# A change to a kernel

A Trainium2 kernel in raw Bass for eight cores. Each change is traced through the code before it is run; then its result is given, and at the end why.

## The inputs

From the reference program:

~~~python
kernel_name = 'mk_sandwich_d1_jaxref_1024_826f98'
def setup_inputs(seed: int = 0):
    np.random.seed(seed)
    _w = jnp.asarray
    def _L0_attn_setup():
        import math
        import jax, jax.numpy as jnp
        import numpy as np
        N_HEAD = 16
        STEP_DIM = 4
        def _make_mask(T):
            m = jnp.tril(jnp.ones((T, T), dtype=jnp.float32))
            cols = jnp.arange(T)
            keep_col = cols % STEP_DIM != STEP_DIM - 1
            return m * keep_col[None, :].astype(jnp.float32)
        key = jax.random.key(seed)
        ks = jax.random.split(key, 9)
        B, T, C = (2, 2048, 1024)
        s = 1.0 / math.sqrt(C)
        return {'x': jax.random.normal(ks[0], (B, T, C), dtype=jnp.float32), 'Wq': jax.random.normal(ks[1], (C, C), dtype=jnp.float32) * s, 'bq': jnp.zeros((C,), dtype=jnp.float32), 'Wk': jax.random.normal(ks[2], (C, C), dtype=jnp.float32) * s, 'bk': jnp.zeros((C,), dtype=jnp.float32), 'Wv': jax.random.normal(ks[3], (C, C), dtype=jnp.float32) * s, 'bv': jnp.zeros((C,), dtype=jnp.float32), 'Wp': jax.random.normal(ks[4], (C, C), dtype=jnp.float32) * s, 'bp': jnp.zeros((C,), dtype=jnp.float32)}
    _L0_attn_in = _L0_attn_setup()
    def _L0_ffn_setup():
        import jax, jax.numpy as jnp
        import numpy as np
        NUM_OPS, B, T, D = (8, 8, 512, 1024)
        key = jax.random.key(seed)
        k1, k2, k3, k4 = jax.random.split(key, 4)
        x = jax.random.normal(k1, (B, T, D), dtype=jnp.float32)
        W = jax.random.normal(k2, (NUM_OPS, D, D), dtype=jnp.float32) * 0.02
        b = jnp.zeros((NUM_OPS, D), dtype=jnp.float32)
        logits = 0.001 * jax.random.normal(k3, (NUM_OPS,), dtype=jnp.float32)
        u = jax.random.uniform(k4, (NUM_OPS,), dtype=jnp.float32, minval=1e-06, maxval=1.0 - 1e-06)
        return {'x': x, 'W': W, 'b': b, 'logits': logits, 'u': u}
    _L0_ffn_in = _L0_ffn_setup()
    _d = {
        "L0_attn_x": _L0_attn_in["x"],
        "L0_attn_Wq": _L0_attn_in["Wq"],
        "L0_attn_bq": _L0_attn_in["bq"],
        "L0_attn_Wk": _L0_attn_in["Wk"],
        "L0_attn_bk": _L0_attn_in["bk"],
        "L0_attn_Wv": _L0_attn_in["Wv"],
        "L0_attn_bv": _L0_attn_in["bv"],
        "L0_attn_Wp": _L0_attn_in["Wp"],
        "L0_attn_bp": _L0_attn_in["bp"],
        "L0_ffn_W": _L0_ffn_in["W"],
        "L0_ffn_b": _L0_ffn_in["b"],
        "L0_ffn_logits": _L0_ffn_in["logits"],
        "L0_ffn_u": _L0_ffn_in["u"],
    }
    _x0 = _d["L0_attn_x"]
    _d["L0_attn_x"] = jax.random.normal(jax.random.fold_in(jax.random.key(seed), 1), (4, 4096, 1024), dtype=_x0.dtype)
    del _x0
    return _d
~~~

## The kernel

This version passes the check below. Parts that the changes do not touch are left out, as marked.

~~~python
import numpy as np
import ml_dtypes
import concourse.bass as bass
import concourse.mybir as mybir
from concourse.bass_utils import run_bass_kernel_spmd
from concourse.bass_core_rust import IndirectOffsetOnAxis
F32 = mybir.dt.float32
BF16 = mybir.dt.bfloat16
I32 = mybir.dt.int32
AF = mybir.ActivationFunctionType
ALU = mybir.AluOpType
AX = mybir.AxisListType
B, T, C, H, D = 4, 4096, 1024, 16, 64
KT = 3072
TQ = 2048
NT = 4
EPS = 1e-5
SBUF_LOW = 2176
SBUF_HIGH = 229368
LOG8 = float(np.log(8.0))
BAND = 86
N0 = [0, 84, 170, 256, 340, 426]
DIAG = [[0], [1], [2, 5], [3, 4]]
def host_masks(r):
    m = np.zeros((128, 6, BAND), dtype=np.float32)
    for j in range(6):
        key = 128 * j + np.arange(128)
        pos = 4 * (key // 3) + key % 3
        query = 2 * (N0[j] + np.arange(BAND)) + r
        m[:, j, :] = pos[:, None] <= query[None, :]
    return np.ascontiguousarray(m.reshape(128, 6 * BAND))
def steps_of(t):
    full = [[(c, 0, 512, 0)] for c in range(6 * t)]
    diag = []
    for js in DIAG:
        off, parts = 0, []
        for j in js:
            parts.append((6 * t + j, N0[j], 512 - N0[j], off))
            off += 512 - N0[j]
        diag.append(parts)
    return full + diag
STEPS = []
FIRST, LAST = [], []
# ... lines 44 to 48 left out
NP = len(STEPS) // 2
BASE = [FIRST[8 * t] for t in range(NT)]
COUNT = [LAST[8 * t + 7] + 1 - FIRST[8 * t] for t in range(NT)]
TAIL = [12, 13, 14, 15]
def masked(s):
    k, parts = STEPS[s]
    return parts[0][0] >= 6 * (k // 8)
def unit_us(u):
    return {"K": 1.32, "Q": 1.73, "V": 1.73, "N": 0.4, "C": 0.2, "O": 1.73, "F": 1.73}[u[0]]
def proj_units(n):
    q = [("Q", n, e) for e in range(8)]
    k0, k1 = [[("K", g, e) for e in range(8)] for g in (2 * n, 2 * n + 1)]
    v0, v1 = [[("V", g, sc, eh) for sc in range(3) for eh in range(2)] for g in (2 * n, 2 * n + 1)]
    k0 = k0[:3] + [("N", "Q", n, 0)] + k0[3:6] + [("N", "Q", n, 1)] + k0[6:]
    v0 = v0[:3] + [("N", "K", 2 * n, 0)] + v0[3:5] + [("N", "K", 2 * n, 1)] + v0[5:]
    v1 = v1[:2] + [("N", "K", 2 * n + 1, 0)] + v1[2:4] + [("N", "K", 2 * n + 1, 1)] + v1[4:] + [("C", n)]
    return q + k0 + v0 + k1 + v1
def lead_units():
    t = [("T", i) for i in range(10)]
    k0, k1 = [[("K", g, e) for e in range(8)] for g in (0, 1)]
    q = [("Q", 0, e) for e in range(8)]
    v0, v1 = [[("V", g, sc, eh) for sc in range(3) for eh in range(2)] for g in (0, 1)]
    nk, nq = [("N", "K", g, h) for g in range(2) for h in range(2)], [("N", "Q", 0, h) for h in range(2)]
    out = t[:3] + k0[:4] + t[3:4] + k0[4:6] + t[4:5] + k0[6:] + t[5:6] + k1[:3] + nk[:1] + k1[3:] + nk[1:2]
    out += v0[:2] + t[6:7] + nk[2:3] + v0[2:4] + t[7:8] + nk[3:] + v0[4:] + t[8:9] + v1[:2] + t[9:]
    out += q + v1[2:3] + nq[:1] + v1[3:4] + nq[1:] + v1[4:5] + [("C", 0)] + v1[5:]
    return out
def post_units():
    o = [[("O", s, eh) for eh in range(2)] for s in range(16)]
    f = [[("F", s, eh) for eh in range(2)] for s in range(16)]
    mid = o[0] + o[1]
    for s in range(2, 12):
        mid += o[s] + f[s - 2]
    mid += f[10] + f[11]
    return mid
# ... lines 84 to 96 left out
def whole(u):
    return (u, 0, 8 if u[0] in "KQVOF" else 1)
def step_us(s):
    return sum(w for _, _, w, _ in STEPS[s][1]) / 512
# ... lines 101 to 113 left out
def token_tiles():
    def kv(g):
        return [("kv", 384 * g + 128 * i, g % 2, 128 * i) for i in range(3)]
    def qt(n):
        return [("q", 512 * n + 128 * i, 2, 128 * i) for i in range(4)]
    out = kv(0) + kv(1) + qt(0)
    for n in range(1, 4):
        out += qt(n) + kv(2 * n) + kv(2 * n + 1)
    return out
TILES = token_tiles()
Q_TILE = [6, 10, 20, 30]
KV_TILE = [0, 3, 14, 17, 24, 27, 34, 37]
# ... lines 126 to 170 left out
        elif u[0] in "KQ":
# ... lines 172 to 242 left out
        by, late = (sp, 1.35) if k < 31 else (act, 1.0)
# ... lines 244 to 274 left out
PE_Q, DVE_Q, ACT_Q, POOL_Q, SP_Q = make_order()
def numbers(queue, *kinds):
    out = {}
    for _, kind, key in queue:
        if kind in kinds:
            out[key] = len(out) + 1
    return out
UNITS = [part[0] for _, kind, part in PE_Q if kind == "unit" and part[1] == 0]
UNIT_N = {u: i + 1 for i, u in enumerate(UNITS)}
LEAD = len(lead_units()) - 10
def bank_number(u):
    return (UNIT_N[u] - 1) % (4 if UNIT_N[u] <= LEAD else 2)
def banks_before():
    last, out = {}, {}
    for u in UNITS:
        if bank_number(u) in last:
            out[u] = last[bank_number(u)]
        last[bank_number(u)] = u
    return out
BEFORE = banks_before()
EVD_N = numbers(DVE_Q, "evict")
EVA_N = numbers(ACT_Q, "evict")
SQ_N = numbers(DVE_Q, "square")
SQUARES = list(SQ_N)
NORM_N = numbers(DVE_Q, "norm")
MASK_N = numbers(POOL_Q, "mask")
ZADD_N = numbers(DVE_Q, "zadd")
FADD_N = numbers(DVE_Q, "fadd")
BROWS = 16
def build_nc():
    nc = bass.Bass("TRN2", target_bir_lowering=False, dynamic_dma_scratch_size=2048)
    xq_d = nc.dram_tensor("xq", [TQ, C], F32, kind="ExternalInput").ap()
    xkv_d = nc.dram_tensor("xkv", [KT, C], F32, kind="ExternalInput").ap()
    wq_d = nc.dram_tensor("wq", [C, C], F32, kind="ExternalInput").ap()
    wk_d = nc.dram_tensor("wk", [C, C], F32, kind="ExternalInput").ap()
    wv_d = nc.dram_tensor("wv", [C, C], F32, kind="ExternalInput").ap()
    wp_d = nc.dram_tensor("wp", [C, C], F32, kind="ExternalInput").ap()
    bq_d = nc.dram_tensor("bq", [128, 8], F32, kind="ExternalInput").ap()
    bk_d = nc.dram_tensor("bk", [128, 8], F32, kind="ExternalInput").ap()
    bv_d = nc.dram_tensor("bv", [1, C], F32, kind="ExternalInput").ap()
    bp_d = nc.dram_tensor("bp", [1, C], F32, kind="ExternalInput").ap()
    wf_d = nc.dram_tensor("wf", [8 * C, C], F32, kind="ExternalInput").ap()
    bf_d = nc.dram_tensor("bf", [8, C], F32, kind="ExternalInput").ap()
    lu_d = nc.dram_tensor("lu", [1, 16], F32, kind="ExternalInput").ap()
    mk_d = nc.dram_tensor("mk", [128, 6 * BAND], F32, kind="ExternalInput").ap()
    out_d = nc.dram_tensor("out", [TQ, C], F32, kind="ExternalOutput").ap()
    zscr_d = nc.dram_tensor("zscr", [32, C], F32, kind="Internal").ap()
# ... lines 322 to 330 left out
    cf[:, 0:8] = 8 - np.arange(8)[None, :]
    cf[:, 8:16] = 128 * np.arange(8)[None, :] + part[:, None]
    for j in range(8):
        cf[:, 16 + j] = part // 32 == j % 4
# ... lines 335 to 337 left out
    def sb(name, shape, dt):
        size = int(np.prod(shape[1:])) * (2 if dt == BF16 else 4)
        place[name] = top[0]
        top[0] += (size + 31) // 32 * 32
        assert top[0] <= SBUF_HIGH
        return nc.alloc_sbuf_tensor_at(name, shape, dt, offset=place[name])
    def over(name, shape, dt, home, skip=0):
        return nc.alloc_sbuf_tensor_at(name, shape, dt, offset=place[home] + skip)
    Ksb = sb("Ksb", [128, 8, 8, 384], BF16)
    Vsb = sb("Vsb", [128, 24, C], BF16)
    QY = sb("QY", [128, NT, 8, 512], BF16)
    wkb = sb("wkb", [128, 8, C], BF16)
    wqb = sb("wqb", [128, 8, C], BF16)
    wvb = sb("wvb", [128, 8, C], BF16)
    Pr = sb("Pr", [128, 4, 2, 512], BF16)
    fmA = sb("fmA", [128, 8, 384], BF16)
# ... lines 354 to 381 left out
    gsc = sb("gsc", [128, 28], F32)
    gcol = sb("gcol", [128, 8], I32)
    gidx = sb("gidx", [128, 1], I32)
    xs_in = [over(f"xin{i}", [128, C], F32, "Vsb", 18 * 2048 + 4096 * i) for i in range(3)]
    fmQ = over("fmQ", [128, 8, 512], BF16, "Ksb", 6 * 6144)
    xs_lead = xs_in + [over(f"xq{i}", [128, C], F32, "QY", 8192 + 4096 * i) for i in range(6)] + [over("xz", [128, C], F32, "zb")]
    tok = [over(f"tok{i}", [128, C], BF16, "Ksb", 6 * 6144 + 8192 + 2048 * i) for i in range(2)]
    wpb = over("wpb", [128, 8, C], BF16, "wqb")
    wfb = over("wfb", [128, 8, C], BF16, "wkb")
    bpb = over("bpb", [128, C], F32, "wvb")
    bfb = over("bfb", [128, C], F32, "wvb", 4096)
    zf = over("zf", [128, C], F32, "wvb", 8192)
    ff = over("ff", [128, C], F32, "wvb", 12288)
    xr = [over(f"xr{i}", [128, C], F32, "fmA", 4096 * i) for i in range(3)] + [over("xr3", [128, C], F32, "ksq")]
    ln3 = over("ln3", [128, C], BF16, "bvb")
    ln3T = [over("ln3Ta", [128, 8, 128], BF16, "bvb", 2048), ln3Tb]
    brow = [over(f"brow{i}", [128, C], BF16, "QY", 2048 * i) for i in range(2)]
    bsel = over("bsel", [128, 128], BF16, "QY", 4096)
    tst = over("tst", [128, 4, 64], F32, "QY", 4608)
    brest = [over(f"brest{i}", [128, C], F32, "QY", 8192 + 4096 * i) for i in range(2)]
    tfo = [yev, zev, zb]
    ln3t = [ln3, over("ln3t", [128, C], BF16, "wvb", 8192)]
    fm = [fmA, fmB, fmQ]
    sps = [nc.alloc_psum_tensor(f"sps{i}", [128, 2, 512], F32) for i in range(2)]
    yzs = nc.alloc_psum_tensor("yz", [128, 2, 512], F32)
    yps, zps = yzs[:, 0, :], yzs[:, 1, :]
    pjs = nc.alloc_psum_tensor("pj", [128, 2, 512], F32)
    pj = [pjs[:, i, :] for i in range(2)]
    tail_ps = [pjs[:], sps[0][:], sps[1][:], yzs[:]]
    lead_banks = pj + [yps, zps]
    def bank(u):
        return lead_banks[bank_number(u)]
    def sem(name):
        return nc.alloc_semaphore(name=name)
    s_lead = [sem(f"s_lead{i}") for i in range(10)]
    s_tok = [sem(f"s_tok{i}") for i in range(3)]
    s_turnin = sem("s_turnin")
    s_feat = sem("s_feat")
    s_cbf = sem("s_cbf")
    s_const = sem("s_const")
    s_lu = sem("s_lu")
    s_bv = sem("s_bv")
    s_w = {(n, h): sem(f"s_{n}{h}") for n in ("wk", "wq", "wv", "wp") for h in range(2)}
# ... lines 425 to 465 left out
    s_zroot = sem("s_zroot")
    s_x1 = sem("s_x1")
    s_xbn = sem("s_xbn")
    s_xstat = sem("s_xstat")
    s_xlog = sem("s_xlog")
    s_xroot = sem("s_xroot")
    s_ln3 = sem("s_ln3")
    s_turn = [sem(f"s_turn{i}") for i in range(2)]
    s_fadd = sem("s_fadd")
    s_fbn = sem("s_fbn")
# ... lines 476 to 478 left out
    s_fin = sem("s_fin")
    s_done = sem("s_done")
    s_brow = sem("s_brow")
    s_ot = sem("s_ot")
    s_ft = sem("s_ft")
    s_tzbn = sem("s_tzbn")
    s_tzst = sem("s_tzst")
    s_tzlog = sem("s_tzlog")
    s_tzroot = sem("s_tzroot")
    s_tx = sem("s_tx")
    s_txbn = sem("s_txbn")
    s_txst = sem("s_txst")
    s_txlog = sem("s_txlog")
    s_txroot = sem("s_txroot")
    s_tln = sem("s_tln")
    s_tfbn = sem("s_tfbn")
    s_tfst = sem("s_tfst")
    s_tflog = sem("s_tflog")
    s_tfroot = sem("s_tfroot")
    s_tfin = sem("s_tfin")
    s_tscale = sem("s_tscale")
    s_tsum = sem("s_tsum")
    s_tdone = sem("s_tdone")
    s_out = [sem(f"s_out{i}") for i in range(4)]
    def evicted(u):
        if u[0] in "KQV":
            return (s_eva, EVA_N[u]) if u in EVA_N else (s_evd, EVD_N[u])
        if u[0] == "N":
            return s_norm, NORM_N[u]
        if u[0] == "C":
            return s_cmax, u[1] + 1
        return (s_zadd, ZADD_N[u[1:]]) if u[0] == "O" else (s_fadd, FADD_N[u[1:]])
    def fm_view(i):
        _, _, slot, col = TILES[i]
        return fm[slot][:, :, col:col + 128]
    def x_of(i):
        return xs_lead[i] if i < 10 else xs_in[i % 3]
    def turn_bank(i):
        return sps[i % 2][:, (i // 2) % 2, :].bitcast(BF16).rearrange("p (c f) -> p c f", c=8)
    def tensor_engine():
        PE = nc.tensor
        def wait_tiles(first, count):
            if first < 10:
                PE.wait_ge(s_feat, first + count)
            else:
                for i in (first + count - 2, first + count - 1):
                    PE.wait_ge(s_fm[i % 2], 16 * (i // 2 - 4))
        def turnin(i):
            PE.wait_ge(s_apply, i + 1)
            if i >= 4:
                PE.wait_ge(s_feat, i - 3)
            for c in range(8):
                mm = PE.transpose(turn_bank(i)[:, c, :], tok[i % 2][:, 128 * c:128 * c + 128], cbf[:, 160:288])
            mm.then_inc(s_turnin, 1)
        def unit(part):
            u, c0, c1 = part
            n = UNIT_N[u]
            ps = bank(u)
            if u in BEFORE and c0 == 0:
                free_sem, free_n = evicted(BEFORE[u])
                PE.wait_ge(free_sem, free_n)
            if u[0] == "K":
# ... lines 541 to 543 left out
                for c in range(c0, c1):
                    if (g, e) == (0, 0) and c % 4 == 0:
                        PE.wait_ge(s_w["wk", c // 4], 16)
                    mm = PE.matmul(ps[:, 0:384], wkb[:, c, 128 * e:128 * e + 128], fm[g % 2][:, c, :],
                                   start=(c == 0), stop=(c == 7))
            elif u[0] == "Q":
# ... lines 550 to 552 left out
                for c in range(c0, c1):
                    if t == 0 and e == 0 and c % 4 == 0:
                        PE.wait_ge(s_w["wq", c // 4], 16)
                    mm = PE.matmul(ps[:], wqb[:, c, 128 * e:128 * e + 128], fmQ[:, c, :],
                                   start=(c == 0), stop=(c == 7))
            elif u[0] == "V":
                _, g, sc, eh = u
                for c in range(c0, c1):
                    if (g, sc, eh) == (0, 0, 0) and c % 4 == 0:
                        PE.wait_ge(s_w["wv", c // 4], 16)
                    mm = PE.matmul(ps[:], fm[g % 2][:, c, 128 * sc:128 * sc + 128],
                                   wvb[:, c, 512 * eh:512 * eh + 512], start=(c == 0), stop=(c == 7))
            elif u[0] == "N":
                w = 384 if u[1] == "K" else 512
                PE.wait_ge(s_sq, SQ_N[u])
                for j in range(4):
                    mm = PE.matmul(ps[32 * j:32 * j + 32, 0:w], cbf[:, 0:32], ksq[:, w * j:w * j + w],
                                   start=True, stop=True, tile_position=(0, 32 * j))
            elif u[0] == "C":
                PE.wait_ge(s_bnd, 4 * (u[1] + 1))
# ... lines 573 to 583 left out
            else:
                _, s, eh = u
                if eh == 0 and c0 == 0:
                    PE.wait_ge(s_turn[s % 2], 16 * (s // 2 + 1))
                for c in range(c0, c1):
                    if s == 0 and eh == 0:
# ... lines 590 to 592 left out
            if c1 == whole(u)[2]:
                mm.then_inc(s_unit, 1)
        def qk(m):
            for s in (2 * m, 2 * m + 1):
# ... lines 597 to 602 left out
                for c, n0, w, off in parts:
# ... lines 604 to 606 left out
                    mm = PE.matmul(sps[s % 2][:, 1, off:off + w], Ksb[64:128, g, hp, kc:kc + 128],
                                   QY[64:128, t, hp, n0:n0 + w], start=True, stop=True, tile_position=(64, 0))
                mm.then_inc(s_qk, 1)
        def qk_ready(t):
            for u in (("K", 2 * t, 7), ("K", 2 * t + 1, 7), ("Q", t, 7)):
                ev_sem, ev_n = evicted(u)
                PE.wait_ge(ev_sem, ev_n)
# ... lines 614 to 640 left out
        def rowsum(m):
# ... lines 642 to 645 left out
            if first and k < 8:
                for hd in range(2):
                    PE.matmul(zps[64 + 32 * hd:96 + 32 * hd, :], cbf[:, 320:352], Pr[:, 2 * m % 4, hd, :],
                              start=True, stop=False, tile_position=(0, 64 + 32 * hd))
            for i in range(len(STEPS[2 * m][1])):
                for a in range(2):
                    _, n0, w, off = STEPS[2 * m + a][1][i]
                    for hd in range(2):
                        j = 32 * (2 * a + hd)
                        mm = PE.matmul(zps[j:j + 32, n0:n0 + w], cbf[:, 288:320], Pr[:, (2 * m + a) % 4, hd, off:off + w],
                                       start=first and not (a == 1 and k < 8), stop=final and off > 0, tile_position=(0, j))
            mm.then_inc(s_pv, 1)
        def tail_begin(s, eh):
            bank = tail_ps[s - 12][:, eh, :]
            PE.matmul(bank, bsel[:], brow[0][:, 512 * eh:512 * eh + 512], start=True, stop=False)
            for c in range(7):
                PE.matmul(bank, QY[:, 3, c, 128 * (s - 12):128 * (s - 11)],
                          wpb[:, c, 512 * eh:512 * eh + 512], start=False, stop=False)
        def tail_end(s, eh):
            PE.matmul(tail_ps[s - 12][:, eh, :], QY[:, 3, 7, 128 * (s - 12):128 * (s - 11)],
                      wpb[:, 7, 512 * eh:512 * eh + 512], start=False, stop=True).then_inc(s_ot, 1)
        def tail_o(s):
            if s == 12:
# ... lines 669 to 671 left out
                    ev_sem, ev_n = evicted(u)
                    PE.wait_ge(ev_sem, ev_n)
            if s == 13:
                PE.wait_ge(s_exp, 2 * NP - 1)
            if s == 14:
                PE.wait_ge(s_exp, 2 * NP)
            if s == 15:
                PE.wait_ge(s_ycopy, 32)
                PE.wait_ge(s_zcopy, 32)
            tail_begin(s, 0)
            if s < 15:
                tail_begin(s, 1)
            else:
                PE.wait_ge(s_ynorm, 32)
                for r in (12, 13, 14):
                    tail_end(r, 0)
                    tail_end(r, 1)
                tail_end(15, 0)
                tail_begin(15, 1)
                tail_end(15, 1)
        def tail_f(s):
            PE.wait_ge(s_turn[s % 2], 16 * (s // 2 + 1))
            for eh in range(2):
                bank = tail_ps[s - 12][:, eh, :]
                PE.matmul(bank, bsel[:], brow[1][:, 512 * eh:512 * eh + 512], start=True, stop=False)
                for c in range(8):
                    mm = PE.matmul(bank, ln3T[s % 2][:, c, :], wfb[:, c, 512 * eh:512 * eh + 512],
                                   start=False, stop=(c == 7))
                mm.then_inc(s_ft, 1)
        PE.wait_ge(s_cbf, 16)
        for _, kind, key in PE_Q:
            if kind == "unit":
                unit(key)
            elif kind == "turnin":
                turnin(key)
            elif kind == "qk":
                qk(key)
            elif kind == "pv":
                pv(key)
                rowsum(key)
            elif kind == "tailo":
                tail_o(key)
            else:
                tail_f(key)
    def vector_engine():
        V = nc.vector
        def stats(i):
            x, st = x_of(i), lnst[:, i % 2, :]
            if i < 10:
                V.wait_ge(s_lead[i], 16)
            else:
                V.wait_ge(s_tok[i % 3], 16 * ((i - 10) // 3 + 1))
            V.bn_stats(out=st[:, 0:6], in_=x[:, 0:512]).then_inc(s_bn, 1)
            V.bn_stats(out=st[:, 6:12], in_=x[:, 512:1024]).then_inc(s_bn, 1)
            V.wait_ge(s_bn, 2 * i + 2)
            V.bn_aggr(out=st[:, 12:14], in_=st[:, 0:12]).then_inc(s_stat, 1)
        def apply(i):
            st = lnst[:, i % 2, :]
            V.wait_ge(s_rstd, i + 1)
            if i >= 12:
                V.wait_ge(s_fm[i % 2], 16 * (i // 2 - 5))
            elif i >= 2:
                V.wait_ge(s_turnin, i - 1)
            V.tensor_scalar(out=tok[i % 2][:], in0=x_of(i)[:], scalar1=st[:, 12:13], scalar2=st[:, 15:16],
                            op0=ALU.subtract, op1=ALU.mult).then_inc(s_apply, 1)
        def evict(u):
            ps = bank(u)
            V.wait_ge(s_unit, UNIT_N[u])
            if u[0] == "V":
# ... lines 741 to 745 left out
            elif u[0] == "K":
                _, g, e = u
                V.tensor_scalar(out=Ksb[:, g, e, :], in0=ps[:, 0:384], scalar1=bkc[:, e:e + 1], scalar2=None,
                                op0=ALU.add).then_inc(s_evd, 1)
            else:
                _, t, e = u
                V.tensor_scalar(out=QY[:, t, e, :], in0=ps[:], scalar1=bqc[:, e:e + 1], scalar2=None,
                                op0=ALU.add).then_inc(s_evd, 1)
        def square(u):
            _, what, n, half = u
            ev_sem, ev_n = evicted((what, n, 4 * half + 3))
            V.wait_ge(ev_sem, ev_n)
            if SQ_N[u] > 1:
                V.wait_ge(s_unit, UNIT_N[SQUARES[SQ_N[u] - 2]])
            if what == "K":
                src = Ksb[:, n, 4 * half:4 * half + 4, :].rearrange("p e f -> p (e f)")
                V.tensor_tensor(out=ksq[:, 0:1536], in0=src, in1=src, op=ALU.mult).then_inc(s_sq, 1)
            else:
                src = QY[:, n, 4 * half:4 * half + 4, :].rearrange("p e f -> p (e f)")
                V.tensor_tensor(out=ksq[:], in0=src, in1=src, op=ALU.mult).then_inc(s_sq, 1)
        def norm(u):
            _, what, n, half = u
            ps = bank(u)
            V.wait_ge(s_unit, UNIT_N[u])
            if what == "K":
                V.reduce_max(out=nkm[:, half, n:n + 1], in_=ps[:, 0:384], axis=AX.X).then_inc(s_norm, 1)
            else:
                V.reduce_max(out=nqm[:, half:half + 1], in_=ps[:], axis=AX.X).then_inc(s_norm, 1)
        def bound(n):
            V.wait_ge(s_norm, max(NORM_N["N", "K", 2 * n + 1, 1], NORM_N["N", "Q", n, 1]))
            V.reduce_max(out=dgt[:, 0:2], in_=nkm[:, :, 0:2 * n + 2], axis=AX.X).then_inc(s_bnd, 1)
            V.wait_ge(s_bnd, 4 * n + 1)
            V.tensor_tensor(out=dgt[:, 2:4], in0=dgt[:, 0:2], in1=nqm[:], op=ALU.mult).then_inc(s_bnd, 1)
            V.wait_ge(s_bnd, 4 * n + 2)
            for h in range(2):
                V.tensor_scalar(out=prodm[:, 4 * h:4 * h + 4], in0=cfs[:, 16 + 4 * h:20 + 4 * h],
                                scalar1=dgt[:, 2 + h:3 + h], scalar2=None, op0=ALU.mult).then_inc(s_bnd, 1)
        def cmax(n):
            V.wait_ge(s_unit, UNIT_N["C", n])
            V.tensor_scalar(out=cc[:], in0=bank(("C", n))[:, 0:8], scalar1=1e-12, scalar2=None,
                            op0=ALU.max).then_inc(s_cmax, 1)
        def negate(n):
            V.wait_ge(s_croot, n + 1)
            V.tensor_scalar(out=negc[:, 8 * n:8 * n + 8], in0=cc[:], scalar1=0.5, scalar2=-1.0,
                            op0=ALU.add, op1=ALU.mult).then_inc(s_negc, 1)
        def select():
            V.wait_ge(s_gum, 2)
# ... lines 793 to 798 left out
            V.wait_ge(s_sel, 3)
            V.tensor_tensor(out=gsc[:, 0:8], in0=gsc[:, 9:17], in1=cfs[:, 0:8], op=ALU.mult).then_inc(s_sel, 1)
            V.wait_ge(s_sel, 4)
            V.reduce_max(out=gsc[:, 17:18], in_=gsc[:, 0:8], axis=AX.X).then_inc(s_sel, 1)
            V.wait_ge(s_sel, 5)
            V.tensor_scalar(out=gsc[:, 18:19], in0=gsc[:, 17:18], scalar1=-1024.0, scalar2=8192.0,
                            op0=ALU.mult, op1=ALU.add).then_inc(s_sel, 1)
            V.tensor_scalar(out=gidx[:], in0=gsc[:, 17:18], scalar1=-1.0, scalar2=8.0,
                            op0=ALU.mult, op1=ALU.add).then_inc(s_sel, 1)
            V.wait_ge(s_sel, 6)
            V.tensor_scalar(out=gcol[:], in0=cfs[:, 8:16], scalar1=gsc[:, 18:19], scalar2=None,
                            op0=ALU.add).then_inc(s_sel, 1)
        def ycopy(k):
            V.wait_ge(s_pv, LAST[k] + 1)
            if k >= 2:
                V.wait_ge(s_ynorm, k - 1)
            V.tensor_copy(out=yev[:, k % 2, :], in_=yps[:]).then_inc(s_ycopy, 1)
            V.tensor_copy(out=zev[:, k % 2, :], in_=zps[:]).then_inc(s_zcopy, 1)
        def zinv(k):
            V.wait_ge(s_zrow[k % 2], 32 * (k // 2 + 1))
            V.tensor_tensor(out=zi[:, k % 2, 0, :], in0=zr[:, k % 2, 0, :], in1=zr[:, k % 2, 1, :],
                            op=ALU.add).then_inc(s_zsum, 1)
            V.wait_ge(s_zsum, k + 1)
            V.reciprocal(out=zi[:, k % 2, 1, :], in_=zi[:, k % 2, 0, :]).then_inc(s_zinv, 1)
        def ynorm(k):
            t, hp = k // 8, k % 8
            V.wait_ge(s_zback[k % 2], 32 * (k // 2 + 1))
            V.tensor_tensor(out=QY[:, t, hp, :], in0=yev[:, k % 2, :], in1=zb[:, k % 2, :],
                            op=ALU.mult).then_inc(s_ynorm, 1)
        def zadd(key):
            s, eh = key
            u = ("O", s, eh)
            if u == ("O", 0, 0):
                V.wait_ge(s_bp, 16)
            V.wait_ge(s_unit, UNIT_N[u])
            if s > 0:
                V.wait_ge(s_x1, 2 * s - 1)
                V.wait_ge(s_zbn, 2 * s - 1 + eh)
            V.tensor_tensor(out=zf[:, 512 * eh:512 * eh + 512], in0=bank(u),
                            in1=bpb[:, 512 * eh:512 * eh + 512], op=ALU.add).then_inc(s_zadd, 1)
        def zstat(s):
            st = zst[:, s % 2, :]
            for eh in range(2):
                V.wait_ge(s_zadd, ZADD_N[s, eh])
                V.bn_stats(out=st[:, 6 * eh:6 * eh + 6], in_=zf[:, 512 * eh:512 * eh + 512]).then_inc(s_zbn, 1)
            V.wait_ge(s_zbn, 2 * s + 2)
            V.bn_aggr(out=st[:, 12:14], in_=st[:, 0:12]).then_inc(s_zstat, 1)
        def x1(s):
            st, xt = zst[:, s % 2, :], xst[:, s % 2, :]
            V.wait_ge(s_zroot, s + 1)
            V.wait_ge(s_res[s % 4], 16 * (s // 4 + 1))
            V.scalar_tensor_tensor(out=xr[s % 4][:], in0=zf[:], scalar=st[:, 15:16], in1=xr[s % 4][:],
                                   op0=ALU.mult, op1=ALU.add).then_inc(s_x1, 1)
            V.tensor_tensor(out=sml[:, s % 4, 0:1], in0=st[:, 12:13], in1=st[:, 15:16], op=ALU.mult).then_inc(s_x1, 1)
            V.wait_ge(s_x1, 2 * s + 1)
            for eh in range(2):
                V.bn_stats(out=xt[:, 6 * eh:6 * eh + 6], in_=xr[s % 4][:, 512 * eh:512 * eh + 512]).then_inc(s_xbn, 1)
            V.wait_ge(s_xbn, 2 * s + 2)
            V.bn_aggr(out=xt[:, 12:14], in_=xt[:, 0:12]).then_inc(s_xstat, 1)
        def layer3(s):
            xt = xst[:, s % 2, :]
            V.wait_ge(s_xroot, s + 1)
            if s > 0:
                V.wait_ge(s_turn[(s - 1) % 2], 16 * ((s - 1) // 2 + 1))
            V.tensor_scalar(out=ln3[:], in0=xr[s % 4][:], scalar1=xt[:, 12:13], scalar2=xt[:, 15:16],
                            op0=ALU.subtract, op1=ALU.mult).then_inc(s_ln3, 1)
        def fadd(key):
            s, eh = key
            u = ("F", s, eh)
            if u == ("F", 0, 0):
                V.wait_ge(s_bf, 16)
            V.wait_ge(s_unit, UNIT_N[u])
            if s > 0:
                V.wait_ge(s_fin, 2 * s - 1)
            V.tensor_tensor(out=ff[:, 512 * eh:512 * eh + 512], in0=bank(u),
                            in1=bfb[:, 512 * eh:512 * eh + 512], op=ALU.add).then_inc(s_fadd, 1)
        def fstat(s):
            st = fst[:, s % 2, :]
            for eh in range(2):
                V.wait_ge(s_fadd, FADD_N[s, eh])
                V.bn_stats(out=st[:, 6 * eh:6 * eh + 6], in_=ff[:, 512 * eh:512 * eh + 512]).then_inc(s_fbn, 1)
            V.wait_ge(s_fbn, 2 * s + 2)
            V.bn_aggr(out=st[:, 12:14], in_=st[:, 0:12]).then_inc(s_fstat, 1)
        def final(s):
            st, x = fst[:, s % 2, :], xr[s % 4]
            V.wait_ge(s_froot, s + 1)
            V.scalar_tensor_tensor(out=x[:], in0=ff[:], scalar=st[:, 15:16], in1=x[:],
                                   op0=ALU.mult, op1=ALU.add).then_inc(s_fin, 1)
            V.scalar_tensor_tensor(out=sml[:, s % 4, 1:2], in0=st[:, 12:13], scalar=st[:, 15:16],
                                   in1=sml[:, s % 4, 0:1], op0=ALU.mult, op1=ALU.add).then_inc(s_fin, 1)
            V.wait_ge(s_fin, 2 * s + 2)
            V.tensor_scalar(out=x[:], in0=x[:], scalar1=sml[:, s % 4, 1:2], scalar2=None,
                            op0=ALU.subtract).then_inc(s_done, 1)
        def tail_z(s):
            j = s - 12
            for eh in range(2):
                V.wait_ge(s_ot, 2 * j + eh + 1)
                V.bn_stats(out=tst[:, j, 6 * eh:6 * eh + 6], in_=tail_ps[j][:, eh, :]).then_inc(s_tzbn, 1)
            V.wait_ge(s_tzbn, 2 * j + 2)
            V.bn_aggr(out=tst[:, j, 12:14], in_=tst[:, j, 0:12]).then_inc(s_tzst, 1)
        def tail_x(s):
            j = s - 12
            x, st = xr[s % 4][:].rearrange("p (a f) -> p a f", a=2), tst[:, j, :]
            V.wait_ge(s_tzroot, j + 1)
            V.wait_ge(s_res[s % 4], 16 * (s // 4 + 1))
            V.scalar_tensor_tensor(out=x, in0=tail_ps[j], scalar=st[:, 15:16], in1=x,
                                   op0=ALU.mult, op1=ALU.add).then_inc(s_tx, 1)
            V.tensor_tensor(out=st[:, 48:49], in0=st[:, 12:13], in1=st[:, 15:16], op=ALU.mult).then_inc(s_tx, 1)
            V.wait_ge(s_tx, 2 * j + 1)
            for eh in range(2):
                V.bn_stats(out=st[:, 16 + 6 * eh:22 + 6 * eh], in_=x[:, eh, :]).then_inc(s_txbn, 1)
            V.wait_ge(s_txbn, 2 * j + 2)
            V.bn_aggr(out=st[:, 28:30], in_=st[:, 16:28]).then_inc(s_txst, 1)
            V.wait_ge(s_txst, 2 * j + 1)
            V.tensor_scalar(out=st[:, 49:50], in0=st[:, 28:29], scalar1=-1.0, scalar2=None,
                            op0=ALU.mult).then_inc(s_txst, 1)
        def tail_fs(s):
            j = s - 12
            for eh in range(2):
                V.wait_ge(s_ft, 2 * j + eh + 1)
                V.bn_stats(out=tst[:, j, 32 + 6 * eh:38 + 6 * eh], in_=tail_ps[j][:, eh, :]).then_inc(s_tfbn, 1)
            V.wait_ge(s_tfbn, 2 * j + 2)
            V.bn_aggr(out=tst[:, j, 44:46], in_=tst[:, j, 32:44]).then_inc(s_tfst, 1)
        def tail_last(s):
            j, x = s - 12, xr[s % 4]
            V.wait_ge(s_tfroot, 3 * j + 1)
            for eh in range(2):
                half = x[:, 512 * eh:512 * eh + 512]
                V.scalar_tensor_tensor(out=half, in0=tail_ps[j][:, eh, :], scalar=tst[:, j, 47:48], in1=half,
                                       op0=ALU.mult, op1=ALU.add).then_inc(s_tfin, 1)
        for _, kind, key in DVE_Q:
            if kind == "fixed":
                V.memset(cst[:, 0:1], EPS).then_inc(s_fixed, 1)
                V.memset(cst[:, 1:2], -LOG8).then_inc(s_fixed, 1)
            elif kind == "select":
                V.wait_ge(s_const, 48)
                select()
# ... lines 936 to 961 left out
            elif kind == "x1":
                x1(key)
            elif kind == "ln3":
                layer3(key)
            elif kind == "fadd":
# ... lines 967 to 979 left out
    def scalar_engine():
        A = nc.scalar
        def rstd(i):
            st = lnst[:, i % 2, :]
            A.wait_ge(s_stat, i + 1)
            A.activation(out=st[:, 14:15], in_=st[:, 13:14], func=AF.Ln, bias=cst[:, 0:1],
                         scale=1.0).then_inc(s_logv, 1)
            A.wait_ge(s_logv, i + 1)
            A.activation(out=st[:, 15:16], in_=st[:, 14:15], func=AF.Exp, scale=-0.5).then_inc(s_rstd, 1)
        def feature(i):
            A.wait_ge(s_turnin, i + 1)
            A.activation(out=fm_view(i), in_=turn_bank(i), func=AF.Copy).then_inc(s_feat, 1)
        def zroot(s):
            st = zst[:, s % 2, :]
            A.wait_ge(s_zstat, s + 1)
            A.activation(out=st[:, 14:15], in_=st[:, 13:14], func=AF.Ln, bias=cst[:, 0:1],
                         scale=1.0).then_inc(s_zlog, 1)
            A.wait_ge(s_zlog, s + 1)
            A.activation(out=st[:, 15:16], in_=st[:, 14:15], func=AF.Exp, scale=-0.5).then_inc(s_zroot, 1)
        def x1root(s):
            st = xst[:, s % 2, :]
            A.wait_ge(s_xstat, s + 1)
            A.activation(out=st[:, 14:15], in_=st[:, 13:14], func=AF.Ln, bias=cst[:, 0:1],
                         scale=1.0).then_inc(s_xlog, 1)
            A.wait_ge(s_xlog, s + 1)
            A.activation(out=st[:, 15:16], in_=st[:, 14:15], func=AF.Exp, scale=-0.5).then_inc(s_xroot, 1)
        def froot(s):
            st = fst[:, s % 2, :]
            A.wait_ge(s_fstat, s + 1)
            A.activation(out=st[:, 14:15], in_=st[:, 13:14], func=AF.Ln, bias=cst[:, 0:1],
                         scale=1.0).then_inc(s_flog, 1)
            A.wait_ge(s_flog, s + 1)
            A.activation(out=st[:, 15:16], in_=st[:, 14:15], func=AF.Exp, scale=-0.5).then_inc(s_froot, 1)
        def evict(u):
            ps = bank(u)
            if u == ("K", 0, 0):
                A.wait_ge(s_const, 48)
            A.wait_ge(s_unit, UNIT_N[u])
            if u[0] == "K":
                _, g, e = u
                A.activation(out=Ksb[:, g, e, :], in_=ps[:, 0:384], func=AF.Identity,
                             bias=bkc[:, e:e + 1], scale=1.0).then_inc(s_eva, 1)
            else:
                _, t, e = u
                A.activation(out=QY[:, t, e, :], in_=ps[:], func=AF.Identity,
                             bias=bqc[:, e:e + 1], scale=1.0).then_inc(s_eva, 1)
        def croot(n):
            A.wait_ge(s_cmax, n + 1)
            A.activation(out=cc[:], in_=cc[:], func=AF.Ln).then_inc(s_clog, 1)
            A.wait_ge(s_clog, n + 1)
            A.activation(out=cc[:], in_=cc[:], func=AF.Exp, scale=0.5, bias=cst[:, 1:2]).then_inc(s_croot, 1)
        def exp(s):
            k, parts = STEPS[s]
            wide = sum(w for _, _, w, _ in parts)
            if s == 2 * FIRST[k] and k % 8 == 0:
                A.wait_ge(s_negc, k // 8 + 1)
            A.wait_ge(s_qk, s + 1)
            if s >= 4:
                A.wait_ge(s_pv, s // 2 - 1)
            A.activation(out=Pr[:, s % 4, :, 0:wide], in_=sps[s % 2][:, :, 0:wide], func=AF.Exp,
                         bias=negc[:, k:k + 1], scale=0.125).then_inc(s_exp, 1)
        def tail_zroot(s):
            st = tst[:, s - 12, :]
            A.wait_ge(s_tzst, s - 11)
            A.activation(out=st[:, 14:15], in_=st[:, 13:14], func=AF.Ln, bias=cst[:, 0:1],
                         scale=1.0).then_inc(s_tzlog, 1)
            A.wait_ge(s_tzlog, s - 11)
            A.activation(out=st[:, 15:16], in_=st[:, 14:15], func=AF.Exp, scale=-0.5).then_inc(s_tzroot, 1)
        def tail_ln(s):
            j, st = s - 12, tst[:, s - 12, :]
            A.wait_ge(s_txst, 2 * j + 2)
            A.activation(out=st[:, 30:31], in_=st[:, 29:30], func=AF.Ln, bias=cst[:, 0:1],
                         scale=1.0).then_inc(s_txlog, 1)
            A.wait_ge(s_txlog, j + 1)
            A.activation(out=st[:, 31:32], in_=st[:, 30:31], func=AF.Exp, scale=-0.5).then_inc(s_txroot, 1)
            A.wait_ge(s_txroot, 2 * j + 1)
            A.activation(out=st[:, 50:51], in_=st[:, 49:50], func=AF.Identity,
                         scale=st[:, 31:32]).then_inc(s_txroot, 1)
            if s == 13:
                A.wait_ge(s_x1, 23)
            else:
                A.wait_ge(s_turn[(s - 2) % 2 if s > 12 else 1], 16 * (6 if s == 12 else (s - 2) // 2 + 1))
            A.wait_ge(s_txroot, 2 * j + 2)
            A.activation(out=ln3t[s % 2][:], in_=xr[s % 4][:], func=AF.Identity, bias=st[:, 50:51],
                         scale=st[:, 31:32]).then_inc(s_tln, 1)
        def tail_froot(s):
            j, st = s - 12, tst[:, s - 12, :]
            A.wait_ge(s_tfst, j + 1)
            A.activation(out=st[:, 46:47], in_=st[:, 45:46], func=AF.Ln, bias=cst[:, 0:1],
                         scale=1.0).then_inc(s_tflog, 1)
            A.wait_ge(s_tflog, j + 1)
            A.activation(out=st[:, 47:48], in_=st[:, 46:47], func=AF.Exp, scale=-0.5).then_inc(s_tfroot, 1)
            A.wait_ge(s_tfroot, 3 * j + 1)
            A.activation(out=st[:, 51:52], in_=st[:, 44:45], func=AF.Identity, bias=st[:, 48:49],
                         scale=st[:, 47:48]).then_inc(s_tfroot, 1)
            A.wait_ge(s_tfroot, 3 * j + 2)
            A.activation(out=st[:, 52:53], in_=st[:, 51:52], func=AF.Identity, scale=-1.0).then_inc(s_tfroot, 1)
        def tail_scale(s):
            j = s - 12
            A.wait_ge(s_tfroot, 3 * j + 3)
            for eh in range(2):
                A.activation(out=tfo[j][:, eh, :], in_=tail_ps[j][:, eh, :], func=AF.Identity,
                             bias=tst[:, j, 52:53], scale=tst[:, j, 47:48]).then_inc(s_tscale, 1)
        def tail_out(s):
            j, x = s - 12, xr[s % 4]
            A.wait_ge(s_tfroot, 3 * j + 3)
            for eh in range(2):
                half = x[:, 512 * eh:512 * eh + 512]
                A.wait_ge(s_tfin, eh + 1)
                A.activation(out=half, in_=half, func=AF.Identity, bias=tst[:, j, 52:53],
                             scale=1.0).then_inc(s_tdone, 1)
        for _, kind, key in ACT_Q:
            if kind == "warm":
                A.wait_ge(s_fixed, 2)
                A.activation(out=gt[:, 0:1], in_=cst[:, 0:1], func=AF.Ln).then_inc(s_warm, 1)
            elif kind == "feature":
                feature(key)
            elif kind == "gumbel":
                A.wait_ge(s_lu, 16)
                A.wait_ge(s_warm, 1)
                A.activation(out=gt[:, 0:8], in_=lub[:, 8:16], func=AF.Ln).then_inc(s_gum, 1)
                A.wait_ge(s_gum, 1)
                A.activation(out=gt[:, 8:16], in_=gt[:, 0:8], func=AF.Ln, scale=-1.0).then_inc(s_gum, 1)
            elif kind == "rstd":
                rstd(key)
# ... lines 1105 to 1142 left out
    def pool_engine():
        G = nc.gpsimd
        def tail_sum(s):
            j, x = s - 12, xr[s % 4]
            for eh in range(2):
                half = x[:, 512 * eh:512 * eh + 512]
                G.wait_ge(s_tscale, 2 * j + eh + 1)
                G.tensor_tensor(out=half, in0=half, in1=tfo[j][:, eh, :], op=ALU.add).then_inc(s_tsum, 1)
        def mask(s):
            k, parts = STEPS[s]
            G.wait_ge(s_exp, s + 1)
            for i, (c, _, _, off) in enumerate(parts):
                j = c - 6 * (k // 8)
                view = Pr[:, s % 4, :, off:off + BAND]
                op = G.tensor_tensor(out=view, in0=view, in1=mk[:, j:j + 1, :].broadcast_to([128, 2, BAND]),
                                     op=ALU.mult)
            op.then_inc(s_mask, 1)
        def load_rows(name, dst, src, h):
            G.dma_start(out=dst[:, 4 * h:4 * h + 4, :],
                        in_=src[512 * h:512 * h + 512, :].rearrange("(c p) f -> p c f", p=128)
                        ).then_inc(s_w[name, h], 16)
# ... lines 1164 to 1183 left out
        def bias_select():
            G.wait_ge(s_brow, 12)
            G.memset(bsel[:], 0.0).then_inc(s_brow, 1)
            for i, p in enumerate((0, 32, 64)):
                G.wait_ge(s_brow, 13 + i)
                G.memset(bsel[p:p + 1, :], 1.0).then_inc(s_brow, 1)
            G.wait_ge(s_brow, BROWS)
        for _, kind, key in POOL_Q:
# ... lines 1192 to 1222 left out
            else:
                G.wait_ge(s_unit, UNIT_N["V", 7, 2, 1])
                G.indirect_dma_start(out=bfb[:], out_offset=None, in_=bf_d,
                                     in_offset=IndirectOffsetOnAxis(gidx[:, 0:1], 0)).then_inc(s_bf, 16)
    def sync_engine():
        S = nc.sync
        def token(i):
            what, row, _, _ = TILES[i]
            src = xkv_d if what == "kv" else xq_d
            if i < 10:
                if i == 3:
                    S.wait_ge(s_w["wk", 1], 16)
                if i == 6:
                    S.wait_ge(s_w["wv", 1], 16)
                S.dma_start(out=x_of(i)[:], in_=src[row:row + 128, :]).then_inc(s_lead[i], 16)
            else:
                if i == 10:
                    S.wait_ge(s_w["wq", 1], 16)
                S.wait_ge(s_apply, i - 2 if i >= 13 else i % 3 + 1)
                S.dma_start(out=x_of(i)[:], in_=src[row:row + 128, :]).then_inc(s_tok[i % 3], 16)
        def feature(i):
            what, row, slot, _ = TILES[i]
            S.wait_ge(s_apply, i + 1)
            if what == "q" and row >= 512:
                S.wait_ge(s_unit, UNIT_N["Q", row // 512 - 1, 7])
            if what == "kv" and row >= 768:
                S.wait_ge(s_unit, UNIT_N["V", row // 384 - 2, 2, 1])
            S.dma_start(out=fm_view(i), in_=tok[i % 2][:], transpose=True).then_inc(s_fm[i % 2], 16)
        for _, kind, key in SP_Q:
            if kind == "token":
# ... lines 1253 to 1274 left out
                S.wait_ge(s_zout, 16 * (key + 1))
                if key > 1:
                    S.wait_ge(s_ynorm, key - 1)
                for hd in range(2):
                    S.dma_start(out=zb[64 * hd:64 * hd + 64, key % 2, :],
                                in_=zscr_d[key, 512 * hd:512 * hd + 512].partition_broadcast(64)
                                ).then_inc(s_zback[key % 2], 16)
            elif kind == "biases":
                S.wait_ge(s_unit, UNIT_N["V", 7, 2, 1])
                S.dma_start(out=bpb[:], in_=bp_d[0].partition_broadcast(128)).then_inc(s_bp, 16)
            elif kind == "resid":
                if key == 0:
                    S.wait_ge(s_unit, UNIT_N["V", 7, 2, 1])
                if key >= 4:
                    S.wait_ge(s_out[key % 4], 16 * (key // 4))
                S.dma_start(out=xr[key % 4][:], in_=xq_d[128 * key:128 * key + 128, :]).then_inc(s_res[key % 4], 16)
            elif kind == "turn":
                if key < 12:
                    S.wait_ge(s_ln3, key + 1)
                else:
                    S.wait_ge(s_tln, key - 11)
                if key >= 14:
                    S.wait_ge(s_ft, 2 * (key - 13))
                elif key >= 2:
                    S.wait_ge(s_unit, UNIT_N["F", key - 2, 1])
                staged = ln3 if key < 12 else ln3t[key % 2]
                S.dma_start(out=ln3T[key % 2][:], in_=staged[:], transpose=True).then_inc(s_turn[key % 2], 16)
            elif kind == "tailstore":
                for eh in range(2):
                    if key < 15:
                        S.wait_ge(s_tsum, 2 * (key - 12) + eh + 1)
                    else:
                        S.wait_ge(s_tdone, eh + 1)
                    S.dma_start(out=out_d[128 * key:128 * key + 128, 512 * eh:512 * eh + 512],
                                in_=xr[key % 4][:, 512 * eh:512 * eh + 512]).then_inc(s_out[key % 4], 16)
            else:
                S.wait_ge(s_done, key + 1)
                S.dma_start(out=out_d[128 * key:128 * key + 128, :], in_=xr[key % 4][:]).then_inc(s_out[key % 4], 16)
        for i in range(4):
            S.wait_ge(s_out[i], 80)
    tensor_engine()
    vector_engine()
    scalar_engine()
    pool_engine()
    sync_engine()
    return nc
_NC_CACHE = {}
def _get_nc():
    if "nc" not in _NC_CACHE:
        _NC_CACHE["nc"] = build_nc()
    return _NC_CACHE["nc"]
# ... lines 1326 to 1366 left out
~~~

## The check

Each version is built for the chip and then run in the instruction-level simulator with its race detector on. The run must end, and the outputs must be finite and agree with the reference within bounds. A version can fail by a data race, a semaphore race, a deadlock, NaN or inf, wrong values, a read of memory that it has not written, or a refusal by the build. The simulator fills memory that was never written with NaN and refuses most reads of bytes that still belong to an earlier tile.

## Change 1, to the kernel above

~~~diff
--- before.py
+++ after.py
@@ -400,7 +400,8 @@
     tst = over("tst", [128, 4, 64], F32, "QY", 4608)
     brest = [over(f"brest{i}", [128, C], F32, "QY", 8192 + 4096 * i) for i in range(2)]
     tfo = [yev, zev, zb]
-    ln3t = [ln3, over("ln3t", [128, C], BF16, "wvb", 8192)]
+    ln3t = [over(f"ln3t{i}", [128, C], BF16, "QY", 8192 + 2048 * i) for i in range(4)]
+    ln3Tt = [over(f"ln3Tt{i}", [128, 8, 128], BF16, "QY", 16384 + 2048 * i) for i in range(4)]
     fm = [fmA, fmB, fmQ]
     sps = [nc.alloc_psum_tensor(f"sps{i}", [128, 2, 512], F32) for i in range(2)]
     yzs = nc.alloc_psum_tensor("yz", [128, 2, 512], F32)
@@ -497,6 +498,7 @@
     s_tfroot = sem("s_tfroot")
     s_tfin = sem("s_tfin")
     s_tscale = sem("s_tscale")
+    s_tturn = [sem(f"s_tturn{i}") for i in range(4)]
     s_tsum = sem("s_tsum")
     s_tdone = sem("s_tdone")
     s_out = [sem(f"s_out{i}") for i in range(4)]
@@ -690,12 +692,12 @@
                 tail_begin(15, 1)
                 tail_end(15, 1)
         def tail_f(s):
-            PE.wait_ge(s_turn[s % 2], 16 * (s // 2 + 1))
+            PE.wait_ge(s_tturn[s - 12], 16)
             for eh in range(2):
                 bank = tail_ps[s - 12][:, eh, :]
                 PE.matmul(bank, bsel[:], brow[1][:, 512 * eh:512 * eh + 512], start=True, stop=False)
                 for c in range(8):
-                    mm = PE.matmul(bank, ln3T[s % 2][:, c, :], wfb[:, c, 512 * eh:512 * eh + 512],
+                    mm = PE.matmul(bank, ln3Tt[s - 12][:, c, :], wfb[:, c, 512 * eh:512 * eh + 512],
                                    start=False, stop=(c == 7))
                 mm.then_inc(s_ft, 1)
         PE.wait_ge(s_cbf, 16)
@@ -903,15 +905,11 @@
             V.wait_ge(s_res[s % 4], 16 * (s // 4 + 1))
             V.scalar_tensor_tensor(out=x, in0=tail_ps[j], scalar=st[:, 15:16], in1=x,
                                    op0=ALU.mult, op1=ALU.add).then_inc(s_tx, 1)
-            V.tensor_tensor(out=st[:, 48:49], in0=st[:, 12:13], in1=st[:, 15:16], op=ALU.mult).then_inc(s_tx, 1)
-            V.wait_ge(s_tx, 2 * j + 1)
+            V.wait_ge(s_tx, j + 1)
             for eh in range(2):
                 V.bn_stats(out=st[:, 16 + 6 * eh:22 + 6 * eh], in_=x[:, eh, :]).then_inc(s_txbn, 1)
             V.wait_ge(s_txbn, 2 * j + 2)
             V.bn_aggr(out=st[:, 28:30], in_=st[:, 16:28]).then_inc(s_txst, 1)
-            V.wait_ge(s_txst, 2 * j + 1)
-            V.tensor_scalar(out=st[:, 49:50], in0=st[:, 28:29], scalar1=-1.0, scalar2=None,
-                            op0=ALU.mult).then_inc(s_txst, 1)
         def tail_fs(s):
             j = s - 12
             for eh in range(2):
@@ -1043,24 +1041,25 @@
             A.wait_ge(s_tzst, s - 11)
             A.activation(out=st[:, 14:15], in_=st[:, 13:14], func=AF.Ln, bias=cst[:, 0:1],
                          scale=1.0).then_inc(s_tzlog, 1)
-            A.wait_ge(s_tzlog, s - 11)
+            A.wait_ge(s_tzlog, 2 * (s - 12) + 1)
             A.activation(out=st[:, 15:16], in_=st[:, 14:15], func=AF.Exp, scale=-0.5).then_inc(s_tzroot, 1)
+            A.wait_ge(s_tzroot, s - 11)
+            A.activation(out=st[:, 48:49], in_=st[:, 12:13], func=AF.Identity,
+                         scale=st[:, 15:16]).then_inc(s_tzlog, 1)
         def tail_ln(s):
             j, st = s - 12, tst[:, s - 12, :]
-            A.wait_ge(s_txst, 2 * j + 2)
+            A.wait_ge(s_txst, j + 1)
             A.activation(out=st[:, 30:31], in_=st[:, 29:30], func=AF.Ln, bias=cst[:, 0:1],
                          scale=1.0).then_inc(s_txlog, 1)
             A.wait_ge(s_txlog, j + 1)
             A.activation(out=st[:, 31:32], in_=st[:, 30:31], func=AF.Exp, scale=-0.5).then_inc(s_txroot, 1)
-            A.wait_ge(s_txroot, 2 * j + 1)
-            A.activation(out=st[:, 50:51], in_=st[:, 49:50], func=AF.Identity,
+            A.wait_ge(s_txroot, 3 * j + 1)
+            A.activation(out=st[:, 49:50], in_=st[:, 28:29], func=AF.Identity,
                          scale=st[:, 31:32]).then_inc(s_txroot, 1)
-            if s == 13:
-                A.wait_ge(s_x1, 23)
-            else:
-                A.wait_ge(s_turn[(s - 2) % 2 if s > 12 else 1], 16 * (6 if s == 12 else (s - 2) // 2 + 1))
-            A.wait_ge(s_txroot, 2 * j + 2)
-            A.activation(out=ln3t[s % 2][:], in_=xr[s % 4][:], func=AF.Identity, bias=st[:, 50:51],
+            A.wait_ge(s_txroot, 3 * j + 2)
+            A.activation(out=st[:, 50:51], in_=st[:, 49:50], func=AF.Identity, scale=-1.0).then_inc(s_txroot, 1)
+            A.wait_ge(s_txroot, 3 * j + 3)
+            A.activation(out=ln3t[j][:], in_=xr[s % 4][:], func=AF.Identity, bias=st[:, 50:51],
                          scale=st[:, 31:32]).then_inc(s_tln, 1)
         def tail_froot(s):
             j, st = s - 12, tst[:, s - 12, :]
@@ -1070,6 +1069,7 @@
             A.wait_ge(s_tflog, j + 1)
             A.activation(out=st[:, 47:48], in_=st[:, 46:47], func=AF.Exp, scale=-0.5).then_inc(s_tfroot, 1)
             A.wait_ge(s_tfroot, 3 * j + 1)
+            A.wait_ge(s_tzlog, 2 * j + 2)
             A.activation(out=st[:, 51:52], in_=st[:, 44:45], func=AF.Identity, bias=st[:, 48:49],
                          scale=st[:, 47:48]).then_inc(s_tfroot, 1)
             A.wait_ge(s_tfroot, 3 * j + 2)
@@ -1293,12 +1293,11 @@
                     S.wait_ge(s_ln3, key + 1)
                 else:
                     S.wait_ge(s_tln, key - 11)
-                if key >= 14:
-                    S.wait_ge(s_ft, 2 * (key - 13))
-                elif key >= 2:
+                if 2 <= key < 12:
                     S.wait_ge(s_unit, UNIT_N["F", key - 2, 1])
-                staged = ln3 if key < 12 else ln3t[key % 2]
-                S.dma_start(out=ln3T[key % 2][:], in_=staged[:], transpose=True).then_inc(s_turn[key % 2], 16)
+                src, dst = (ln3, ln3T[key % 2]) if key < 12 else (ln3t[key - 12], ln3Tt[key - 12])
+                landed = s_turn[key % 2] if key < 12 else s_tturn[key - 12]
+                S.dma_start(out=dst[:], in_=src[:], transpose=True).then_inc(landed, 16)
             elif kind == "tailstore":
                 for eh in range(2):
                     if key < 15:
~~~

### Trace

1. The hunks, in order.
- Buffers: `ln3t` becomes four [128, C] bf16 tiles at QY bytes 8192 + 2048·i. New `ln3Tt` is four [128, 8, 128] bf16 tiles at QY bytes 16384 + 2048·i.
- Semaphores: four new `s_tturn`.
- `tail_f`: waits on `s_tturn[s - 12]` and reads `ln3Tt[s - 12]`.
- `tail_x`: loses the DVE writes of tst columns 48 and 49. `s_tx` and `s_txst` now rise once per tile.
- `tail_zroot`: ACT writes column 48. `s_tzlog` rises twice per tile.
- `tail_ln`: ACT writes 49 and then 50. `s_txroot` rises three times per tile. The waits on `s_x1` and `s_turn` go.
- `tail_froot`: gains a wait on `s_tzlog`.
- SP "turn": keys 12 to 15 use the new buffers and semaphores. The `s_ft` wait, and the F-unit wait for keys 12 and 13, go.

2. Placement. QY is [128, 4, 8, 512] bf16, so each t takes 8192 bytes of the partition. The `ln3t` tiles cover 8192..16384, which is t=1. The `ln3Tt` tiles cover 16384..24576, which is t=2. The t=3 part, which `tail_begin` still reads, starts at 24576 and is untouched. `brow` takes 0..4096, `bsel` 4096..4352 and `tst` 4608..5632, so none overlaps. No SBUF is added, since both groups lie over QY. Overlaps do exist with `brest` (8192..16384) and with the six lead `xq` tiles (8192..32768).

3. Can ACT write `ln3t[0]` while QY t=1 is still read by O units 4..7, or can the DMA write `ln3Tt[0]` while O units 8..11 read t=2? `post_units` puts all O units for s < 12 before the tail. The chain to the first write is `tail_end(...).then_inc(s_ot, 1)`, then DVE `V.wait_ge(s_ot, 2 * j + eh + 1)`, `s_tzst`, ACT `s_tzroot`, DVE `tail_x`, `s_txst`, and ACT `tail_ln`. The Trainium skill's TensorE page says matmuls complete in program order, so `s_ot` reaching 1 means that every earlier O and qk matmul has read its operands. The DVE writes of QY t=1 and t=2 by `ynorm` come before those O matmuls. The `xq` lead tiles were consumed by `apply` long before. Nothing open remains against QY itself.

4. Can `ln3t` overwrite `brest` before the bias rows have been built? The body of bias_row is left out. The printed `bias_select` begins `G.wait_ge(s_brow, 12)` and only then clears `bsel` and sets its three rows, taking the count to 16 (12 + 1 + 3). The first tail matmul reads `bsel` and `brow[0]`; its wait is in the omitted lines of `tail_o`. These operands are unchanged, and a valid read of `bsel` must follow its memsets, hence the twelve earlier row operations. `tail_ln(12)` follows `s_ot`, which follows that matmul. The new writes therefore inherit an order after count 12, with the one unseen line being the PE wait itself.

5. `s_tx` and `s_txst`. For j=0 DVE adds one to `s_tx` and waits for 1. For j=2 it waits for 3 after three increments, and for j=3 it waits for 4. `bn_aggr` then makes `s_txst` j+1, and ACT waits `A.wait_ge(s_txst, j + 1)`. Columns 28 and 29 are mean and variance from `out=st[:, 28:30]`; `Ln` reads 29. The printed code has no other wait on either semaphore. The wait `V.wait_ge(s_tx, j + 1)` still puts the write of `xr` before `bn_stats`, so ACT's read of `xr` also follows it.

6. `s_tzlog`. For j=0, `Ln` makes 1, `Exp` waits for 1, `s_tzroot` becomes 1, ACT waits for it, and Identity on column 12 with scale column 15 makes `s_tzlog` 2. For j=1, `Ln` makes 3 and the wait is for 3; for j=3 it is 7, then 8. Every increment comes from one engine in tile order, and a threshold of 2j+1 needs all the earlier ones. Could DVE start `tail_x` before column 48 is there? It reads only 15, 13 and lower columns, and then writes 16..29, so 48 is not needed by it.

7. Column 48's one reader is `tail_froot`, as bias. Its new line is `A.wait_ge(s_tzlog, 2 * j + 2)`: 2 for j=0, 8 for j=3, exactly the count after that tile's Identity. Can this wait block? `tail_froot` first waits on `s_tfst`, which descends from `tail_f`, `tail_ln`, `tail_x` and so `tail_zroot` of the same tile. The increment is already issued ahead on ACT's queue.

8. `s_txroot`. For j=0, `Exp` makes 1 (wait 1), column 49 = mean·rstd makes 2 (wait 2), column 50 = −that makes 3 (wait 3). For j=1 the thresholds are 4, 5, 6; for j=3 they are 10, 11, 12. The last activation computes rstd·x − mean·rstd, the same quantity as before, where DVE negated the mean first. Column 49 now has a single writer, on ACT, and every same-engine read after write has a wait between.

9. What did the removed waits protect? `s_x1` at 23 guarded `zf` under the old `ln3t` at wvb 8192; that address is no longer used by `ln3t`. `s_turn` guarded the reuse of `ln3` and of the second staging tile; now each tile j has its own staging. The F(10,1), F(11,1) and `s_ft` waits guarded `ln3T[key % 2]`; keys 12..15 now write four separate tiles, once each. No reused buffer is left without a guard.

10. The new transposes. SP waits `S.wait_ge(s_tln, key - 11)`, which is 1 for key 12 and 4 for key 15, so the source has been written by ACT. The destination [128, 8, 128] matches the old shape, the dtype is bf16, and offsets are multiples of 32 bytes. All printed transposes issue from SP, so they form one stream, which the skill's DMA page does not forbid. Each completion adds 16 to its own semaphore, and `tail_f` waits for 16, so two in flight cannot fill one another's count.

11. PSUM: `tail_f(s)` restarts bank pair `tail_ps[s - 12]`. Its wait on `s_tturn` follows `s_tln`, which follows `tail_x`'s read of that pair, which follows `tail_z`'s. Banks of other tiles are disjoint. The old wait of `s_turn[s % 2]` for F units with s < 12 keeps its counts, since keys 0..11 still add to `s_turn`. The last counts there are 96 per semaphore, enough for `layer3` and the F units.

12. Progress: all removed waits only loosen SP and ACT. `tail_out`, `tail_scale` and the stores keep their thresholds, and `s_out` still ends at 48 + 32 = 80. The new operands are SBUF column scalars on ACT, and a bf16 SBUF stationary operand on PE, both legal.

13. Weighing. No fault was found. The riskiest new access is the ACT write of `ln3t` over `brest`, closed by `G.wait_ge(s_brow, 12)` ahead of `bsel`, which feeds the matmuls behind `s_ot`. The remaining doubt is in the omitted queue dispatch and bias lines. The forecast is that the version passes.

Verdict before the run: it passes the check (chance of passing: 90 in 100).

### Result

The version passed the check. It also gave the right result on a Trainium2 chip.

## Why change 1 passed

A near version failed with a semaphore race:

~~~text
SemaphoreRace: SP (I-11437) increments semaphore 188:s_turn0 from 112 to 128 and is not ordered after PE (I-6999)'s wait for it >= 112, which can be met by SP (I-11433) (incremented it to 112) and also by this update: on hardware the wait may pass after either.
~~~

From that version to this one:

~~~diff
--- before.py
+++ after.py
@@ -499,4 +499,5 @@
     s_tfin = sem("s_tfin")
     s_tscale = sem("s_tscale")
+    s_tturn = [sem(f"s_tturn{i}") for i in range(4)]
     s_tsum = sem("s_tsum")
     s_tdone = sem("s_tdone")
@@ -692,5 +693,5 @@
                 tail_end(15, 1)
         def tail_f(s):
-            PE.wait_ge(s_turn[s % 2], 16 * (s // 2 + 1))
+            PE.wait_ge(s_tturn[s - 12], 16)
             for eh in range(2):
                 bank = tail_ps[s - 12][:, eh, :]
@@ -1296,5 +1297,6 @@
                     S.wait_ge(s_unit, UNIT_N["F", key - 2, 1])
                 src, dst = (ln3, ln3T[key % 2]) if key < 12 else (ln3t[key - 12], ln3Tt[key - 12])
-                S.dma_start(out=dst[:], in_=src[:], transpose=True).then_inc(s_turn[key % 2], 16)
+                landed = s_turn[key % 2] if key < 12 else s_tturn[key - 12]
+                S.dma_start(out=dst[:], in_=src[:], transpose=True).then_inc(landed, 16)
             elif kind == "tailstore":
                 for eh in range(2):
~~~

The place most likely to break is the pair of transposes in flight. Keys 14 and 15 lost `S.wait_ge(s_ft, 2 * (key - 13))`. SP now waits only on `s_tln`, so key 14 may issue before PE passes its wait for key 12.

The near version still counted both on `s_turn[key % 2]`. Keys 0, 2, 4, 6, 8 and 10 bring `s_turn0` to 96, key 12 to 112 and key 14 to 128, while PE's `16 * (s // 2 + 1)` is 112 for s = 12. The message names exactly this: SP (I-11437) from 112 to 128 against PE (I-6999)'s wait for 112, which SP (I-11433) also meets. That these are keys 14 and 12 and `tail_f(12)` follows from the counts.

The message shows it, and the Trainium skill's DMA page agrees: two DMAs in flight on one semaphore can fill each other's count, so a wait for the first one's count alone can be met by either; the page advises one semaphore per in-flight slot.

In the kernel before the change the removed `s_ft` wait held key 14 until `tail_f(12)` had finished. Here `s_tturn[key - 12]` takes one DMA each, and `PE.wait_ge(s_tturn[s - 12], 16)` can be met by that DMA alone. Separate `ln3t` and `ln3Tt` tiles replace the buffer guards that went with it.

The trace in hindsight. The forecast was right. Step 10 decided it: "Each completion adds 16 to its own semaphore", with step 9 on the buffers whose guards were removed. Step 6 is false in "It reads only 15, 13 and lower columns": of `tst`, `tail_x` reads column 15 and, through `in_=st[:, 16:28]`, columns 16 to 27; its read of column 12 was removed. Column 48 is still not read there, so its conclusion stands. Step 12 is false in "all removed waits only loosen SP and ACT": DVE lost `V.wait_ge(s_txst, 2 * j + 1)` too, but together with the column 49 write that it served, so nothing was left unordered by it. Step 3 (the PE queue order) and step 4 (the wait before the first tail matmul) rested on left-out lines. The simulator's pass reports no race in either, and the chip run gave the right result; that single run does not prove their ordering.

To carry over. When a change drops the wait that kept a later DMA from being issued before an earlier one's consumer had passed its wait, check whether both DMAs increment the same semaphore. If they do, and the later increment is not ordered after the earlier DMA's completion either, it can meet the earlier wait even where the buffers are separate.
